# A change to a kernel

A Trainium2 kernel in Tile. Each change is traced through the code before it is run; then its result is given, and at the end why.

## The inputs

From the reference program:

~~~python
kernel_name = 'mk_gnn_resnorm_d4_gnn_r16_1344f4'
~~~

The reference program's inputs, by name, type and shape:

~~~text
x: float32 [3125, 128]
src: int32 [53125]
dst: int32 [53125]
edge_attr_32: float32 [53125, 32]
edge_attr_32_n2: float32 [53125, 32]
edge_type_16: int32 [53125]
edge_type_8: int32 [53125]
L0_gnn_W1: float32 [4, 128, 128]
L0_gnn_b1: float32 [4, 128]
L0_gnn_W2: float32 [4, 128, 128]
L0_gnn_b2: float32 [4, 128]
L1_gnn_W: float32 [8, 128, 128]
L1_gnn_root: float32 [128, 128]
L1_gnn_bias: float32 [128]
L2_gnn_weight: float32 [8, 128, 128]
L2_gnn_comp: float32 [16, 8]
L2_gnn_attn_w1: float32 [320, 128]
L2_gnn_attn_b1: float32 [128]
L2_gnn_attn_w2: float32 [128, 1]
L2_gnn_attn_b2: float32 [1]
L2_gnn_update: float32 [128, 128]
L3_gnn_W: float32 [8, 128, 128]
L3_gnn_bias_term: float32 [8, 128]
L3_gnn_gate_weight: float32 [8, 128, 1]
L3_gnn_gate_bias: float32 [8, 1]
L3_gnn_loop_weight: float32 [128, 128]
~~~

## The kernel

This version passes the check below. Parts that the changes do not touch are left out, as marked.

~~~python
import math
from contextlib import ExitStack
import concourse.bass as bass
import concourse.tile as tile
from concourse import mybir
from concourse._compat import with_exitstack
from concourse.masks import make_identity
F32 = mybir.dt.float32
BF16 = mybir.dt.bfloat16
I32 = mybir.dt.int32
AF = mybir.ActivationFunctionType
OP = mybir.AluOpType
AX = mybir.AxisListType
PE = mybir.EngineType.PE
P = 128
N = 3125
D = 128
E = 53125
NB = (N + P - 1) // P
NP = NB * P
TAIL = N - (NB - 1) * P
BANK = 512
BPB = BANK // P
NCH = (NB + BPB - 1) // BPB
EP = 125
EC = E // EP
NT = (E + NB * (P - 1)) // P
NT = (NT + 7) // 8 * 8
REC = 4
GRP = 8
RB = 2 * BANK
EPS = 1e-5
W = 16
WA = 12
TE = (E + P - 1) // P
FULL = TE - 1
LASTN = E - FULL * P
QR = TE // 4
F16 = mybir.dt.float16
# ... lines 40 to 45 stand in the diff
LINE = N - 9 - 8 * E // P
LATE = [16, 20, 24, 28, 32, 36]
PADDST = 4095
@with_exitstack
def any_order(ctx: ExitStack, tc: tile.TileContext, a: dict, out: bass.AP):
    nc = tc.nc
    R8 = a["L1_gnn_W"].shape[0]
    R16, NBASE = a["L2_gnn_comp"].shape
    NL = a["L0_gnn_W1"].shape[0]
    DE = a["edge_attr_32"].shape[1]
    const = ctx.enter_context(tc.tile_pool(name="const", bufs=1))
    dram = ctx.enter_context(tc.tile_pool(name="dram", bufs=1, space=bass.MemoryType.DRAM))
    psum = ctx.enter_context(tc.tile_pool(name="psum", bufs=1, space=bass.MemoryType.PSUM))
# ... lines 59 to 62 left out
    xtab = [dram.tile([NP, D], F32, name=f"xtab{l}") for l in range(NL)]
# ... lines 64 to 66 left out
    ident = const.tile([P, P], F32, name="ident")
    make_identity(nc, ident)
    iota_row = const.tile([P, P], F32, name="iota_row")
    nc.gpsimd.iota(iota_row, pattern=[[1, P]], base=0, channel_multiplier=0,
                   allow_small_or_imprecise_dtypes=True)
    iota_p = const.tile([P, 1], F32, name="iota_p")
    nc.gpsimd.iota(iota_p, pattern=[[0, 1]], base=0, channel_multiplier=1,
                   allow_small_or_imprecise_dtypes=True)
# ... lines 75 to 78 left out
    eps = const.tile([P, 1], F32, name="eps")
# ... lines 80 to 83 left out
    srcI = const.tile([P, NT], I32, name="srcI")
# ... lines 85 to 95 left out
    def row(ap, n):
        return bass.AP(tensor=ap.tensor, offset=ap.offset, ap=[[0, P], [1, n]])
    with tc.tile_pool(name="bins", bufs=1) as bp:
        raw = {}
        for n_, eng in (("dst", nc.sync), ("src", nc.scalar), ("edge_type_8", nc.sync), ("edge_type_16", nc.scalar)):
# ... lines 101 to 112 left out
        nc.vector.tensor_scalar(blkI, raw["dst"], 7, None, op0=OP.arith_shift_right)
        blk = bp.tile([EP, EC], F32, name="blk")
        nc.vector.tensor_copy(blk, blkI)
        dstf = bp.tile([EP, EC], F32, name="dstf")
        nc.vector.tensor_copy(dstf, raw["dst"])
        nc.vector.tensor_copy(meta[:, :, 0], raw["src"])
# ... lines 119 to 127 left out
        cnt = bp.tile([EP, NB], F32, name="cnt")
        nc.vector.tensor_copy(cnt, rank[:, :, EC - 1])
        before = bp.tile([P, P], F32, name="before")
        nc.vector.tensor_scalar(before, iota_row, iota_p, None, op0=OP.is_gt)
# ... lines 132 to 141 left out
        base = bp.tile([P, NB], F32, name="base")
# ... lines 143 to 155 left out
        nc.vector.scalar_tensor_tensor(rowI, posI, float(NT), tileI, op0=OP.mult, op1=OP.add)
# ... lines 157 to 163 left out
        nc.gpsimd.iota(iota_t, pattern=[[1, NT]], base=0, channel_multiplier=0,
                       allow_small_or_imprecise_dtypes=True)
# ... lines 166 to 171 left out
        W1 = load("W1", [P, NL, D], a["L0_gnn_W1"].rearrange("l i o -> i l o"))
        W2 = load("W2", [P, NL, D], a["L0_gnn_W2"].rearrange("l i o -> i l o"))
# ... lines 174 to 176 left out
        b2 = load("b2", [P, NL * D], row(a["L0_gnn_b2"], NL * D))
        rW = load("rW", [P, R8, D], a["L1_gnn_W"].rearrange("r i o -> i r o"))
        root = load("root", [P, D], a["L1_gnn_root"])
        rbias = load("rbias", [1, D], a["L1_gnn_bias"].rearrange("(a o) -> a o", a=1))
        aw1s = load("aw1s", [P, D], a["L2_gnn_attn_w1"][0:D, :])
        aw1d = load("aw1d", [P, D], a["L2_gnn_attn_w1"][D:2 * D, :])
        aw1e = load("aw1e", [2 * DE, D], a["L2_gnn_attn_w1"][2 * D:2 * D + 2 * DE, :])
        ab1 = load("ab1", [1, D], a["L2_gnn_attn_b1"].rearrange("(a o) -> a o", a=1))
        aw2 = load("aw2", [P, D], row(a["L2_gnn_attn_w2"], D))
        ab2 = load("ab2", [P, 1], row(a["L2_gnn_attn_b2"], 1))
        upd = load("upd", [P, D], a["L2_gnn_update"])
        gW = load("gW", [P, R8, D], a["L3_gnn_W"].rearrange("r i o -> i r o"))
# ... lines 189 to 191 left out
        gloop = load("gloop", [P, D], a["L3_gnn_loop_weight"])
        esrc = load("esrc", [R16, 1], a["src"][0:R16].rearrange("(p o) -> p o", o=1))
        edst = load("edst", [R16, 1], a["dst"][0:R16].rearrange("(p o) -> p o", o=1))
        ea = const.tile([R16, 2 * DE], F32, name="ea")
# ... lines 196 to 205 left out
    gat = ctx.enter_context(tc.tile_pool(name="gat", bufs=8))
    ohp = ctx.enter_context(tc.tile_pool(name="ohp", bufs=6))
    big = ctx.enter_context(tc.tile_pool(name="big", bufs=1))
    wk = ctx.enter_context(tc.tile_pool(name="wk", bufs=2))
    bases = ctx.enter_context(tc.tile_pool(name="bases", bufs=1))
    def blocks(j):
        b0 = j * BPB
# ... lines 213 to 218 left out
        _, v = nc.values_load_multi_w_load_instructions(
            boff[0:1, which, t0:t0 + GRP], engines=[PE], min_val=0, max_val=most,
            skip_runtime_bounds_check_because="a count of at most NB - 1 blocks, times a constant")
        return v
    def gather(dst, table, idx):
        nc.gpsimd.indirect_dma_start(out=dst, out_offset=None, in_=table,
                                     in_offset=bass.IndirectOffsetOnAxis(ap=idx, axis=0))
    def aggregate(table, idx, weight=None, feature_major=False, beside=None):
# ... lines 227 to 230 left out
                xg = gat.tile([P, D], F32, name="xg")
# ... lines 232 to 245 left out
        off = offsets(t0, 1, (NB - 1) * R8)
# ... lines 247 to 250 left out
        off = offsets(t0, 1, (NB - 1) * R8)
# ... lines 252 to 265 left out
    def layer_norm(r, dst, nb):
        s = wk.tile([P, BPB], F32, name="ln_s")
        nc.vector.tensor_reduce(s[:, :nb], r, AX.X, OP.add)
        nc.vector.tensor_scalar(s[:, :nb], s[:, :nb], 1.0 / D, None, op0=OP.mult)
        nc.vector.tensor_tensor(r, r, s[:, :nb].unsqueeze(2).to_broadcast([P, nb, D]), OP.subtract)
        sq = wk.tile([P, BPB, D], F32, name="ln_sq")
        nc.scalar.activation(sq[:, :nb, :], r, AF.Square)
        v = wk.tile([P, BPB], F32, name="ln_v")
        nc.vector.tensor_reduce(v[:, :nb], sq[:, :nb, :], AX.X, OP.add)
        nc.scalar.activation(v[:, :nb], v[:, :nb], AF.Sqrt, bias=eps, scale=1.0 / D)
        nc.vector.reciprocal(v[:, :nb], v[:, :nb])
        nc.vector.tensor_tensor(dst, r, v[:, :nb].unsqueeze(2).to_broadcast([P, nb, D]), OP.mult)
    def transpose_x(j):
        b0, nb = blocks(j)
# ... lines 280 to 283 left out
        b0, nb = blocks(j)
# ... lines 285 to 290 left out
        rows = table.rearrange("(n r) o -> n (r o)", r=w.shape[1])
# ... lines 292 to 298 left out
                to = wk.tile([P, RB], F32, name="to", bufs=2)
# ... lines 300 to 358 left out
        b0, nb = blocks(j)
# ... lines 360 to 366 left out
    ends = []
    for n_, idx in (("xs", esrc), ("xd", edst)):
# ... lines 369 to 387 left out
        b0, nb = blocks(j)
# ... lines 389 to 397 left out
        b0, nb = blocks(j)
# ... lines 399 to 406 left out
    def gated(to, ps):
        nc.vector.tensor_tensor(to, ps, gbias, OP.add)
        pr = wk.tile([P, RB], F32, name="pr", bufs=1)
# ... lines 410 to 421 left out
    for j in range(NCH):
        b0, nb = blocks(j)
        r = residual(j)
        y = wk.tile([P, BPB, D], F32, name="y", bufs=2)
        layer_norm(r[:, :nb], y[:, :nb], nb)
        full = min(nb, NB - 1 - b0)
        if full:
            nc.sync.dma_start(out[b0 * P:(b0 + full) * P, :].rearrange("(b p) d -> p b d", p=P), y[:, :full])
# ... lines 430 to 449 stand in the diff
    identh = keep_.tile([P, P], BF16, name="identh")
    regs = keep_.tile([33, TE], I32, name="regs")
    offs, sto = regs[0:1, :], regs[32:33, :]
    lo, hi = pre["lo"], pre["hi"]
    found = keep_.tile([QR, 1], F32, name="found")
    tmp_ctx = ExitStack()
    tmp = tmp_ctx.enter_context(tc.tile_pool(name="g_tmp", bufs=1, side="right"))
    raw, f = {}, {}
    for n, (name, pad) in enumerate((("dst", PADDST), ("src", 0), ("edge_type_8", 0), ("edge_type_16", 0))):
        eng = (nc.sync, nc.scalar)[n % 2]
# ... lines 460 to 469 left out
    nc.gpsimd.iota(iotah, pattern=[[1, NK]], base=0, channel_multiplier=0, allow_small_or_imprecise_dtypes=True)
    nc.gpsimd.iota(iota, pattern=[[1, 2 * P]], base=0, channel_multiplier=0, allow_small_or_imprecise_dtypes=True)
    at = tmp.tile([1, TE], F32, name="at")
    nc.gpsimd.iota(at, pattern=[[1, TE]], base=0, channel_multiplier=0, allow_small_or_imprecise_dtypes=True)
    line = tmp.tile([1, TE], F32, name="line")
    nc.gpsimd.iota(line, pattern=[[8, TE]], base=LINE, channel_multiplier=0, allow_small_or_imprecise_dtypes=True)
    nc.vector.memset(ones, 1.0)
    def turn(dst, r, copy):
        pt = psum.tile([P, BANK], F32, name="pa", bufs=3)
# ... lines 479 to 482 left out
        f[name] = into if into is not None else tmp.tile([QR, 4, P], F32, name="f_" + name)
# ... lines 484 to 486 left out
    lohi = psum.tile([P, 2, BANK], F32, name="pr", bufs=1)
# ... lines 488 to 490 left out
            nc.tensor.matmul(lohi[0:1, i, k * QR:k * QR + m], f["dst"][:, k, c:c + 1], ident[:QR, :m], start=True, stop=True)
    nc.tensor.matmul(lohi[0:1, 1, TE - 1:TE], f["dst"][:, 3, LASTN - 1:LASTN], ident[:QR, QR - 1:QR], start=True, stop=True)
    fl("src")
    rel = tmp.tile([QR, 4, P], F32, name="rel")
    nc.vector.tensor_tensor(rel, f["dst"], f["dst"][:, :, 0:1].to_broadcast([QR, 4, P]), OP.subtract)
    sbI = tmp.tile([QR, 4, P], I32, name="sbI")
    nc.vector.tensor_scalar(sbI, raw["src"], 7, None, op0=OP.arith_shift_right)
# ... lines 498 to 500 left out
    nc.vector.scalar_tensor_tensor(kb, sb, float(WK), rel, op0=OP.mult, op1=OP.add)
    mod = tmp.tile([QR, 4, P], F32, name="mod")
    nc.vector.scalar_tensor_tensor(mod, sb, -float(P), f["src"], op0=OP.mult, op1=OP.add)
# ... lines 504 to 517 left out
    row = tmp.tile([1, TE], F32, name="row")
# ... lines 519 to 523 left out
    nc.vector.tensor_tensor(same[:, 1:], lo[:, 1:], hi[:, :FULL], OP.is_equal)
    nc.vector.tensor_tensor(row, row, same, OP.mult)
    nc.vector.tensor_scalar(row, row, float(WA), 0.0, op0=OP.add, op1=OP.max)
    nc.vector.tensor_scalar(sto, row, float(WA), None, op0=OP.min)
    def later(i, r):
        t = tmp.tile([P, TE], F32, name="turned", bufs=2)
        turn(t, r, nc.scalar.copy)
        nc.sync.dma_start(keys[:, i, :], t)
# ... lines 532 to 537 stand in the diff
            later(0, rel)
        elif i == 2:
            t8 = fl("edge_type_8", sb)
            later(3, t8)
        elif i == 3:
            nc.vector.scalar_tensor_tensor(mod, rel, float(R8), f["edge_type_8"], op0=OP.mult, op1=OP.add)
            later(1, mod)
        elif i == 4:
# ... lines 546 to 552 left out
    def checks(own):
        first, last = dst0[:, 0, :], dst0[:, 1, :]
# ... lines 555 to 577 left out
        rows = own.tile([1, 1], F32, name="rows")
# ... lines 579 to 584 left out
    xs = []
    def room():
        late_ctx["xs"] = ctx.enter_context(tc.tile_pool(name="g_xs", bufs=1, side="right"))
        late_ctx["wk"] = ctx.enter_context(tc.tile_pool(name="g_wk", bufs=1, side="right"))
        xs.extend(late_ctx["xs"].tile([P, BPB if j < NCH - 1 else NB - BPB * (NCH - 1), 3, D], BF16, name=f"xs{j}")
                  for j in range(NCH))
        nc.vector.memset(xs[NCH - 1], 0.0)
        return late_ctx["wk"]
    def cols(j):
        return j * BANK, min(N, (j + 1) * BANK)
    def values(rowap, engine, bounds):
        _, v = nc.values_load_multi_w_load_instructions(
# ... lines 597 to 609 stand in the diff
    def first_parts(j):
        b0, nb = blocks(j)
        xn = wk.tile([P, BPB, D], F32, name="xn")
# ... lines 613 to 619 stand in the diff
            m = min(P, N - b * P)
# ... lines 621 to 634 stand in the diff
        b0, nb = blocks(j)
        acc = psum.tile([P, BANK], F32, name="acc", bufs=2)
        for s in range(NB):
            for i in range(3):
                nc.tensor.matmul(acc[:, :n], xs[s // BPB][:, s % BPB, i, :], AT[:, s, c0:c1],
                                 start=s == 0 and i == 0, stop=s == NB - 1 and i == 2)
                if (3 * s + i) % 2:
                    yield
        hT = wk.tile([P, BANK], F32, name="hT")
        nc.vector.tensor_copy(hT[:, :n], acc[:, :n])
        yield
        pr = psum.tile([P, 2, BANK], F32, name="pr", bufs=1)
        nc.tensor.matmul(pr[:, 0, :n], W1[l], hT[:, :n], start=True, stop=True)
        yield
        yT = wk.tile([P, BANK], F32, name="yT")
        nc.scalar.activation(yT[:, :n], pr[:, 0, :n], AF.Relu, bias=b1[:, l:l + 1])
        yield
        rows = P if nb > 1 else n
# ... lines 653 to 659 stand in the diff
    sp_ctx = ExitStack()
    def keep(l, j, pr, rows, nb):
        b0 = j * BPB
# ... lines 663 to 669 stand in the diff
        for j in range(NCH):
            b0, nb = blocks(j)
            rows = P if b0 + nb < NB else TAIL
            (nc.sync, nc.scalar)[j % 2].dma_start(xs[j][:rows, :nb], xsd[l][b0 * P:b0 * P + (nb - 1) * P + rows].rearrange(
                "(b p) i d -> p b i d", p=rows))
    with tc.tile_pool(name="g_hot", bufs=4) as hots:
        old = None
        under = []
        for t in range(TE):
            if t % GRP == 0:
                n = min(GRP, TE - t)
                og = values(offs[:, t:t + n], mybir.EngineType.Activation, [low(u) for u in range(t, t + n)])
                sg = values(sto[:, t:t + n], PE, [(0, WA)] * n)
            if t in LATE:
                late(LATE.index(t))
            if t == LATE[-1]:
# ... lines 686 to 697 stand in the diff
            nc.vector.tensor_scalar(ohk, iotah, keyb[:, t:t + 1], None, op0=OP.is_equal)
            ps = psum.tile([P, BANK], F32, name="pa", bufs=3)[:, :NK]
            nc.tensor.matmul(ps, ohs, ohk, start=True, stop=t == 0)
            ps3 = ps.rearrange("p (s w) -> p s w", w=WK)
            if t > 0:
                nc.tensor.matmul(ps3[:, :, 0:1], old[0], old[1].rearrange("p (s w) -> p s w", w=WK)[:, :, bass.ds(sg[t % GRP], 1)],
# ... lines 704 to 709 stand in the diff
            for j in range(NCH):
                if t == last_tile(cols(j)[1]):
                    add_self(j)
                    under.append(dense(0, j, keep))
    with tc.tile_pool(name="g_checks", bufs=1) as own:
        checks(own)
    keep_ctx.close()
    ep = outer.enter_context(tc.tile_pool(name="f_edges", bufs=1))
    edges = ep.tile([P, 4, TE], F32, name="edges")
    nc.scalar.dma_start(edges, keys[:, :, :])
# ... lines 720 to 731 stand in the diff
        rows = P if b0 + nb < NB else TAIL
        xi = last.tile([P, BPB, D], F32, name="xi", bufs=2)
        nc.scalar.dma_start(xi[:rows, :nb, :], a["x"][b0 * P:b0 * P + (nb - 1) * P + rows, :].rearrange(
            "(b p) d -> p b d", p=rows))
        nc.vector.tensor_tensor(xi[:rows, :nb, :], xi[:rows, :nb, :],
                                b2[l][:rows].unsqueeze(1).to_broadcast([rows, nb, D]), OP.add)
        return xi
    last = ctx.enter_context(tc.tile_pool(name="g_last", bufs=1))
    xi = [input_rows(0)]
    def norm(l, j, pr, rows, nb):
        b0 = j * BPB
        if j + 1 < NCH:
# ... lines 744 to 757 stand in the diff
    for k in range(nb):
        nc.vector.bn_stats(st[:, k, :], r[:, k, :])
        nc.vector.bn_aggr(mv[:, k, :], st[:, k, :])
    rs = wk.tile([P, BPB], F32, name="ln_rs", bufs=2)[:rows, :nb]
    nc.scalar.activation(rs, mv[:, :, 1], AF.Sqrt, bias=eps[:rows])
    nc.vector.reciprocal(rs, rs)
    for k in range(nb):
        nc.vector.tensor_scalar(dst[:, k, :], r[:, k, :], mv[:, k, 0:1], rs[:, k:k + 1], op0=OP.subtract, op1=OP.mult)
# ... lines 766 to 773 left out
def in_order(ctx: ExitStack, tc: tile.TileContext, a: dict, out: bass.AP, pre: dict):
    nc = tc.nc
    R8 = a["L1_gnn_W"].shape[0]
    R16, NBASE = a["L2_gnn_comp"].shape
    NL = a["L0_gnn_W1"].shape[0]
    DE = a["edge_attr_32"].shape[1]
    GX = D + R8
    ident, iota, ones, lo = (pre[k] for k in ("ident", "iota", "ones", "lo"))
    dram = ctx.enter_context(tc.tile_pool(name="f_dram", bufs=1, space=bass.MemoryType.DRAM))
    xtab = [dram.tile([NP, D], F32, name=f"fx{l}") for l in range(2)]
    gtab = dram.tile([NP, GX], F32, name="gtab")
# ... lines 785 to 826 stand in the diff
        W2["aw1s"] = load("aw1s", [P, D], a["L2_gnn_attn_w1"][0:D, :])
        W2["aw1d"] = load("aw1d", [P, D], a["L2_gnn_attn_w1"][D:2 * D, :])
        W2["aw1e"] = load("aw1e", [2 * DE, D], a["L2_gnn_attn_w1"][2 * D:2 * D + 2 * DE, :])
        W2["ab1"] = load("ab1", [1, D], a["L2_gnn_attn_b1"].rearrange("(a o) -> a o", a=1))
        W2["aw2"] = load("aw2", [P, D], row(a["L2_gnn_attn_w2"], D))
        W2["ab2"] = load("ab2", [P, 1], row(a["L2_gnn_attn_b2"], 1))
        W2["upd"] = load("upd", [P, D], a["L2_gnn_update"])
        W2["bases"] = load("bases", [P, NBASE, D], a["L2_gnn_weight"].rearrange("b i o -> i b o"))
        W2["gW"] = gW = load("gW", [P, R8, D], a["L3_gnn_W"].rearrange("r i o -> i r o"))
        W2["gb8"] = load("gb8", [R8, D], a["L3_gnn_bias_term"])
        W2["ggb"] = load("ggb", [P, R8], row(a["L3_gnn_gate_bias"], R8))
# ... lines 838 to 847 stand in the diff
        nc.scalar.copy(eaT, pt[:2 * DE, :R16])
# ... lines 849 to 858 stand in the diff
            nc.vector.tensor_reduce(V[:, r:r + 1], gg, AX.X, OP.add)
        nc.vector.tensor_add(gconst, gconst, W2["ggb"])
        rep = W2["rep"] = const.tile([R16, GRP, R16], F32, name="f_rep")
        nc.vector.tensor_copy(rep, ident[:R16, :R16].unsqueeze(1).to_broadcast([R16, GRP, R16]))
        mine = const.tile([GRP, GRP, R16], F32, name="f_mine")
        nc.vector.tensor_copy(mine, ident[:GRP, :GRP].unsqueeze(2).to_broadcast([GRP, GRP, R16]))
        pt = psum.tile([P, P], F32, name="pm", bufs=2)
        nc.tensor.matmul(pt[:, :GRP], mine.rearrange("k q r -> k (q r)"), ident[:GRP, :GRP], start=True, stop=True)
        mask = W2["mask"] = const.tile([P, GRP], F32, name="f_mask")
        nc.scalar.copy(mask, pt[:, :GRP])
        dcol = W2["dcol"] = const.tile([P, W, NBASE], F32, name="f_dcol")
        nc.vector.tensor_copy(dcol, iota[:, :W].unsqueeze(2).to_broadcast([P, W, NBASE]))
    def values(rowap, engine, bounds):
        _, v = nc.values_load_multi_w_load_instructions(
# ... lines 873 to 892 stand in the diff
        nc.tensor.transpose(pt[:, :m], x, ident[:m, :m])
# ... lines 894 to 900 stand in the diff
        b = 0
        def coefficients(t):
            m = min(GRP, TE - t)
            oh = hots(et16, R16, "h16", t)
            pt = psum.tile([P, BANK], F32, name="pr", bufs=1)
            nc.tensor.transpose(pt[:m * R16, :P], oh[:, :m].rearrange("p q r -> p (q r)"), ident)
            ohT = wk.tile([P, P], F32, name="ohT")
            nc.scalar.copy(ohT[:m * R16], pt[:m * R16, :P])
            pc = psum.tile([P, BANK], F32, name="pr", bufs=1)
# ... lines 910 to 914 left out
        for t in range(TE):
# ... lines 916 to 919 left out
            if t % GRP == 0:
                m = min(GRP, TE - t)
                if counted:
                    r8 = hots(et8, R8, "h8" + "ab"[layer == 3], t, cdt)
                    hq = hots(dlq, WQ, "hq" + "ab"[layer == 3], t, cdt)
                else:
                    if t == 0:
                        coefficients(0)
# ... lines 928 to 936 stand in the diff
                nc.vector.tensor_tensor(rg[:, :n], r8[:, t0 % GRP:t0 % GRP + n, :], xg[:, :n, D:GX], OP.mult)
                g = wk.tile([P, 4], F32, name="g")
                nc.vector.tensor_reduce(g[:, :n], rg[:, :n], AX.X, OP.add)
                ready = [(u, xg, rg[:, u % 4, :], g[:, u % 4:u % 4 + 1]) for u in range(t0, t + 1)]
            elif layer == 3:
                ready = []
            else:
                ready = [(t, xg, r8[:, q, :] if counted else None, None)]
            for u, x, r, gate in ready:
# ... lines 946 to 959 left out
                last = u % 4 == 3 or u == TE - 1
# ... lines 961 to 967 left out
                while b < NB and last_tile(min(N, (b + 1) * P)) <= u and (last or not counted):
                    c1 = min(N, (b + 1) * P)
# ... lines 970 to 976 left out
        pb = psum.tile([P, D], F32, name="pm", bufs=2)[:s.shape[2]]
# ... lines 978 to 986 left out
    def finish1(b, blk, s):
        m = s.shape[2]
        xb = rows_of(xtab[0], b)
        pt = psum.tile([P, P], F32, name="pm", bufs=2)
# ... lines 991 to 995 left out
        pb = psum.tile([P, D], F32, name="pm", bufs=2)[:m]
        nc.tensor.matmul(pb, xt, root, start=True, stop=True)
        acc = wk.tile([P, D], F32, name="acc")[:m]
        nc.vector.tensor_tensor(acc, pb, rbias[:m], OP.add)
        for h in range(0, R8, BPB):
            pr = psum.tile([P, BANK], F32, name="pr", bufs=1)[:m]
            for r in range(BPB):
                nc.tensor.matmul(pr[:, r * D:(r + 1) * D], s[:, h + r, :], rW[:, h + r, :], start=True, stop=True)
            for r in range(BPB):
# ... lines 1005 to 1013 stand in the diff
        if t == 120:
            later_weights()
# ... lines 1016 to 1027 stand in the diff
    nc.tensor.matmul(pb[:R16, :D], gT[:, 1, :], W2["aw1d"], start=False, stop=False)
    nc.tensor.matmul(pb[:R16, :D], W2["eaT"], W2["aw1e"], start=False, stop=False)
    nc.tensor.matmul(pb[:R16, :D], ones[0:1, :R16], W2["ab1"], start=False, stop=True)
    eh = const.tile([R16, D], F32, name="f_eh")
    nc.vector.scalar_tensor_tensor(eh, pb[:R16, :D], 0.0, W2["aw2"][:R16, :], op0=OP.max, op1=OP.mult)
# ... lines 1033 to 1037 left out
    pt = psum.tile([P, P], F32, name="pm", bufs=2)
# ... lines 1039 to 1042 left out
    nc.vector.tensor_tensor(bd, W2["mask"].unsqueeze(2).to_broadcast([P, GRP, NBASE]),
                            acr.unsqueeze(1).to_broadcast([P, GRP, NBASE]), OP.mult)
    def finish2(b, blk, s):
        m = s.shape[2]
        xb = rows_of(xtab[1], b)
        xt = turned(xb)
        pd = psum.tile([P, P], F32, name="pm", bufs=2)[:, :m]
        nc.tensor.matmul(pd, ones[:R8, :], cnt[:, blk], start=True, stop=True)
        nc.scalar.copy(cnt[:, blk], zero[:R8].to_broadcast([R8, m]))
# ... lines 1052 to 1058 stand in the diff
        nc.tensor.matmul(pg[:, :R8], xt, W2["V"], start=True, stop=True)
# ... lines 1060 to 1067 stand in the diff
        xt = turned(xb)
        def first(pb):
            nc.tensor.matmul(pb, xt, W2["gloop"], start=True, stop=False)
            nc.tensor.matmul(pb, cnt[:, blk], W2["gb8"], start=False, stop=False)
# ... lines 1072 to 1078 stand in the diff
    pp = ctx.enter_context(tc.tile_pool(name="pre", bufs=1))
    pre = {
        "ident": pp.tile([P, P], F32, name="p_ident"),
        "iota": pp.tile([P, 2 * P], F32, name="p_iota"),
        "ones": pp.tile([P, P], F32, name="p_ones"),
        "lo": pp.tile([1, TE], F32, name="lo"),
        "hi": pp.tile([1, TE], F32, name="hi"),
        "flag": pp.tile([1, 1], I32, name="flag"),
# ... lines 1087 to 1111 left out
~~~

## The check

Each version is built for the chip and then run in the instruction-level simulator with its race detector on. The run must end, and the outputs must be finite and agree with the reference within bounds. A version can fail by a data race, a semaphore race, a deadlock, NaN or inf, wrong values, a read of memory that it has not written, or a refusal by the build. The simulator fills memory that was never written with NaN and refuses most reads of bytes that still belong to an earlier tile. Tile gives a tile its slot at its first write; tiles of one tag take their slots in the order in which the code first writes them, while other ready work may be reordered; a deadlock over slots is found when the kernel is built.

## Change 1, to the kernel above

~~~diff
--- before.py
+++ after.py
@@ -40,6 +40,11 @@
 WK = WA + 1
 NK = NB * WK
 WQ = 40
+B1, B2 = NB - 5, NB - 2
+Z1, Z2 = B1 * P, B2 * P + 1
+EARLY = {1: 16, 2: 16, 3: 20}
+NEAR = max(EARLY.values())
+FROM = {1: B1, 2: B2, 3: B2}
 NR = 8
 DGRP = 16
 DRIFT = 40.0
@@ -430,20 +435,18 @@
         if full < nb:
             nc.sync.dma_start(out[(NB - 1) * P:, :], y[:TAIL, full])
 @with_exitstack
-def gin_layers(ctx: ExitStack, tc: tile.TileContext, a: dict, pre: dict, outer: ExitStack, eps, srcI, xtab):
+def gin_layers(ctx: ExitStack, tc: tile.TileContext, a: dict, pre: dict, outer: ExitStack, eps, idx, xtab, tail, zero_rows, AT, parts, srcrow, start):
     nc = tc.nc
     NL = a["L0_gnn_W1"].shape[0]
     R8 = a["L1_gnn_W"].shape[0]
     ident, iota, ones, flag = (pre[k] for k in ("ident", "iota", "ones", "flag"))
     dram = ctx.enter_context(tc.tile_pool(name="g_dram", bufs=1, space=bass.MemoryType.DRAM))
     psum = ctx.enter_context(tc.tile_pool(name="g_psum", bufs=1, space=bass.MemoryType.PSUM))
-    big = ctx.enter_context(tc.tile_pool(name="g_big", bufs=1, side="right"))
     keep_ctx = ExitStack()
     keep_ = keep_ctx.enter_context(tc.tile_pool(name="g_keep", bufs=1))
     xsd = [dram.tile([NP, 3, D], BF16, name=f"xsd{l}") for l in range(NL - 1)]
     keys = dram.tile([P, 4, TE], F32, name="keys")
     srcs = dram.tile([P, TE], I32, name="srcs")
-    AT = big.tile([P, NB, N + WA], BF16, name="AT")
     places = keep_.tile([P, 2, TE], F32, name="places")
     srcmod, keyb = places[:, 0, :], places[:, 1, :]
     iotah = keep_.tile([P, NK], F16, name="iotah")
@@ -532,6 +535,10 @@
     turnedI = tmp.tile([P, TE], I32, name="turnedI")
     def late(i):
         if i == 0:
+            rowh = tmp.tile([NEAR // 4, 4 * P], F16, name="rowh")
+            nc.vector.tensor_scalar(rowh, f["src"][:NEAR // 4].rearrange("q k p -> q (k p)"), -float(B1 * P), None, op0=OP.add)
+            nc.sync.dma_start(srcrow.rearrange("(q e) -> q e", q=NEAR // 4), rowh)
+            further(nc, f["src"], f["src"])
             turn(turnedI, f["src"], nc.vector.tensor_copy)
             nc.sync.dma_start(srcs[:, :], turnedI)
         elif i == 1:
@@ -597,13 +604,16 @@
             rowap, engines=[engine], min_val=0, max_val=max(b for _, b in bounds),
             skip_runtime_bounds_check_because="the drift of every tile was checked before this path was taken")
         return [x.with_bounds(min_val=b[0], max_val=b[1]) for x, b in zip(v, bounds)]
-    def split(xn, to, nb, rows=P):
-        for i in range(3):
-            if i < 2:
-                nc.scalar.copy(to[:rows, :nb, i, :], xn[:rows, :nb, :])
-                nc.vector.tensor_tensor(xn[:rows, :nb, :], xn[:rows, :nb, :], to[:rows, :nb, i, :], OP.subtract)
-            else:
-                nc.vector.tensor_copy(to[:rows, :nb, i, :], xn[:rows, :nb, :])
+    def split(xn, to, nb, rows=P, rest=None):
+        x = xn[:rows, :nb, :]
+        for i in range(2):
+            y = x if rest is None else rest[:rows, :nb, :]
+            tc.keep_in_program_order(nc.scalar.copy(to[:rows, :nb, i, :], x))
+            yield
+            tc.keep_in_program_order(nc.vector.tensor_tensor(y, x, to[:rows, :nb, i, :], OP.subtract))
+            x = y
+            yield
+        tc.keep_in_program_order(nc.vector.tensor_copy(to[:rows, :nb, 2, :], x))
     def blocks(j):
         b0 = j * BPB
         return b0, min(BPB, NB - b0)
@@ -613,7 +623,9 @@
         rows = P if b0 + nb < NB else TAIL
         nc.sync.dma_start(xn[:rows, :nb, :], a["x"][b0 * P:b0 * P + (nb - 1) * P + rows, :].rearrange(
             "(b p) d -> p b d", p=rows))
-        split(xn, xs[j], nb, rows)
+        for _ in range(6):
+            yield
+        yield from split(xn, xs[j], nb, rows)
     def add_self(j):
         b0, nb = blocks(j)
         for b in range(b0, b0 + nb):
@@ -621,14 +633,14 @@
             o = AT[:, b, b * P:b * P + m]
             nc.vector.tensor_tensor(o, o, identh[:, :m], OP.add)
     W1, W2, b2 = {}, {}, {}
-    def weights(l):
+    def weights(l, eng):
         W1[l] = wk.tile([P, D], F32, name="W1", bufs=2)
-        nc.scalar.dma_start(W1[l], a["L0_gnn_W1"][l])
+        eng.dma_start(W1[l], a["L0_gnn_W1"][l])
         W2[l] = wk.tile([P, D], F32, name="W2", bufs=2)
-        nc.scalar.dma_start(W2[l], a["L0_gnn_W2"][l])
+        eng.dma_start(W2[l], a["L0_gnn_W2"][l])
         b2[l] = wk.tile([P, D], F32, name="b2", bufs=2)
         ap = a["L0_gnn_b2"][l]
-        nc.scalar.dma_start(b2[l], bass.AP(tensor=ap.tensor, offset=ap.offset, ap=[[0, P], [1, D]]))
+        eng.dma_start(b2[l], bass.AP(tensor=ap.tensor, offset=ap.offset, ap=[[0, P], [1, D]]))
     def dense(l, j, finish):
         c0, c1 = cols(j)
         n = c1 - c0
@@ -653,7 +665,7 @@
         for q in range(nb):
             nc.tensor.matmul(pr[:rows, 1, q * P:(q + 1) * P], yT[:, q * P:q * P + rows], W2[l], start=True, stop=True)
         yield
-        finish(l, j, pr[:rows, 1, :nb * D].rearrange("p (q d) -> p q d", d=D), rows, nb)
+        yield from finish(l, j, pr[:rows, 1, :nb * D].rearrange("p (q d) -> p q d", d=D), rows, nb)
     def run(stages):
         for _ in stages:
             pass
@@ -663,7 +675,8 @@
         xn = wk.tile([P, BPB, D], F32, name="xn")
         nc.vector.tensor_tensor(xn[:rows, :nb, :], pr, b2[l][:rows].unsqueeze(1).to_broadcast([rows, nb, D]), OP.add)
         sp = sp_pool.tile([P, BPB, 3, D], BF16, name="sp")
-        split(xn, sp, nb, rows)
+        yield
+        yield from split(xn, sp, nb, rows)
         nc.sync.dma_start(xsd[l][b0 * P:b0 * P + (nb - 1) * P + rows].rearrange("(b p) i d -> p b i d", p=rows),
                           sp[:rows, :nb])
     def back(l):
@@ -686,12 +699,13 @@
                 wk = room()
                 b1 = wk.tile([P, NL], F32, name="b1")
                 with nc.allow_non_contiguous_dma(reason="a few columns"):
-                    nc.scalar.dma_start(b1, a["L0_gnn_b1"].rearrange("l o -> o l"))
-                weights(0)
-                nc.scalar.dma_start(srcI, srcs[:, :])
+                    nc.sync.dma_start(b1, a["L0_gnn_b1"].rearrange("l o -> o l"))
+                weights(0, nc.sync)
+                zero_rows()
+                tc.keep_in_program_order(nc.scalar.dma_start(idx["all"], srcs[:, :]))
                 sp_pool = sp_ctx.enter_context(tc.tile_pool(name="g_parts", bufs=1, side="right"))
-            if t % 8 == 5 and (t - LATE[-1]) // 8 in range(NCH):
-                first_parts((t - LATE[-1]) // 8)
+            if t > LATE[-1] and (t - LATE[-1]) % 9 == 1 and (t - LATE[-1]) // 9 < NCH:
+                under.append(first_parts((t - LATE[-1]) // 9))
             ohs = hots.tile([P, P], BF16, name="ohs")
             nc.vector.tensor_scalar(ohs, iotah[:, :P], srcmod[:, t:t + 1], None, op0=OP.is_equal)
             ohk = hots.tile([P, NK], BF16, name="ohk", bufs=3)
@@ -704,6 +718,9 @@
                                  start=False, stop=True)
             old = (ohs, ohk)
             nc.scalar.copy(AT[:, :, bass.ds(og[t % GRP], WA)], ps3[:, :, :WA])
+            if t == TE - 1:
+                for layer, z in ((1, Z1), (2, Z2)):
+                    tc.keep_in_program_order(nc.vector.tensor_scalar(idx[layer], idx["all"][:, :NEAR], z, None, op0=OP.min))
             for stages in list(under):
                 if next(stages, "done") == "done":
                     under.remove(stages)
@@ -720,12 +737,12 @@
     for stages in under:
         run(stages)
     for l in range(1, NL - 1):
-        weights(l)
+        weights(l, nc.scalar)
         back(l - 1)
         for j in range(NCH):
             run(dense(l, j, keep))
     l = NL - 1
-    weights(l)
+    weights(l, nc.scalar)
     back(l - 1)
     def input_rows(j):
         b0, nb = blocks(j)
@@ -744,14 +761,42 @@
             xi.append(input_rows(j + 1))
         xn = wk.tile([P, BPB, D], F32, name="xn")
         nc.vector.tensor_tensor(xn[:rows, :nb, :], pr, xi[j][:rows, :nb, :], OP.add)
-        y = last.tile([P, BPB, D], F32, name="y")
-        layer_norm(nc, wk, eps, xn[:rows, :nb, :], y[:rows, :nb, :], rows, nb)
-        nc.sync.dma_start(xtab[b0 * P:b0 * P + (nb - 1) * P + rows, :].rearrange("(b p) d -> p b d", p=rows),
-                          y[:rows, :nb, :])
+        if nb > 1:
+            y = last.tile([P, BPB, D], F32, name="y")
+            layer_norm(nc, wk, eps, xn[:, :nb, :], y[:, :nb, :], P, nb)
+            if b0 < B1:
+                nc.sync.dma_start(xtab[b0 * P:(b0 + nb) * P, :].rearrange("(b p) d -> p b d", p=P), y[:, :nb, :])
+            else:
+                for u, v in ((B1, B2), (B2, NB - 1)):
+                    nc.sync.dma_start(xtab[at_row(u):at_row(u) + (v - u) * P, :].rearrange("(b p) d -> p b d", p=P),
+                                      y[:, u - b0:v - b0, :])
+                rest = last.tile([P, BPB, D], F32, name="rest")
+                beside_last.append(split(y, parts[:, :nb, :, :D], nb, rest=rest))
+        else:
+            layer_norm(nc, wk, eps, xn[:rows, :1, :], tail[:, 0:1, :D], rows, 1)
+            nc.sync.dma_start(xtab[at_row(NB - 1):at_row(NB - 1) + TAIL, :], tail[:, 0, :D])
+            small_parts(nc, parts[:rows, B2 - B1 + 1, :, :D], tail[:, 0, :D], xn[:rows, 0, :])
+        if b0 + nb == B1:
+            start()
+        yield
+    beside_last = []
     for j in range(NCH):
-        run(dense(l, j, norm))
+        for k, _ in enumerate(dense(l, j, norm)):
+            if beside_last and k > 3 * NB // 2:
+                next(beside_last[0], None)
+    run(beside_last[0])
     sp_ctx.close()
     return edges
+def at_row(b):
+    return b * P + (b >= B1) + (b >= B2)
+def further(nc, dst, x):
+    nc.vector.scalar_tensor_tensor(dst, x, float(B2 * P), x, op0=OP.is_ge, op1=OP.add)
+    nc.vector.scalar_tensor_tensor(dst, dst, float(B1 * P), dst, op0=OP.is_ge, op1=OP.add)
+def small_parts(nc, to, y, rest):
+    nc.vector.tensor_copy(to[:, 0, :], y)
+    nc.vector.tensor_tensor(rest, y, to[:, 0, :], OP.subtract)
+    nc.vector.tensor_copy(to[:, 1, :], rest)
+    nc.vector.tensor_tensor(to[:, 2, :], rest, to[:, 1, :], OP.subtract)
 def layer_norm(nc, wk, eps, r, dst, rows, nb):
     st = wk.tile([P, BPB, 6], F32, name="ln_st", bufs=2)[:rows, :nb]
     mv = wk.tile([P, BPB, 2], F32, name="ln_mv", bufs=2)[:rows, :nb]
@@ -785,42 +830,103 @@
     own = ctx.enter_context(tc.tile_pool(name="f_own", bufs=1))
     eps = own.tile([P, 1], F32, name="f_eps")
     nc.vector.memset(eps, EPS)
-    srcI = own.tile([P, TE], I32, name="f_srcI")
-    edges = gin_layers(tc, a, pre, ctx, eps, srcI, xtab[0])
+    idx = {n: own.tile([P, w], I32, name=f"f_idx_{n}") for n, w in (("all", TE), (1, NEAR), (2, NEAR))}
+    srcrow = dram.tile([NEAR * P], F16, name="srcrow")
+    width = 2 * (N + WA)
+    words = (NB * width + 63) // 64 * 16
+    arena = ctx.enter_context(tc.tile_pool(name="f_arena", bufs=1, side="right")).tile([P, words], F32, name="arena")
+    AT = arena.bitcast(BF16)[:, :NB * (N + WA)].rearrange("p (s c) -> p s c", s=NB)
+    def view(off, shape, dt):
+        size = math.prod(shape[1:]) * (2 if dt in (BF16, F16) else 4)
+        v = arena[:shape[0], off // 4:(off + size) // 4]
+        if dt != F32:
+            v = v.bitcast(dt)
+        names = "abc"[:len(shape) - 1]
+        return v.rearrange(f"p ({' '.join(names)}) -> p {' '.join(names)}", **{n: k for n, k in zip(names, shape[1:])})
+    def in_row(s, off=0):
+        return (s * width + 63) // 64 * 64 + off
+    QUAD = 4 * GX * 4
+    ring = [view(in_row(s, k * QUAD), [P, 4, GX], F32) for s in range(3) for k in range(2)]
+    sources = view(in_row(3), [P, 16 * P], F16), view(in_row(5), [P, (NEAR - 16) * P], F16)
+    parts = view(in_row(4), [P, NB - B1, 3, GX], BF16)
+    first_hots = [view(in_row(16 + i), [P, EARLY[1] * P], BF16) for i in range(NB - B1)]
+    SUMS = (4 * words - (N + W) * NR * 4) // 64 * 64
+    spots = {"cnt": in_row(5, 2 * (NEAR - 16) * P)}
+    spots["rW"] = spots["cnt"] + 4 * NP
+    spots["gW"] = spots["rW"] + 4 * R8 * D
+    spots["ring"] = spots["gW"] + 4 * R8 * D
+    ring += [view(o, [P, 4, GX], F32) for o in (spots["ring"], in_row(3, 2 * 16 * P), in_row(4, 2 * 3 * GX * (NB - B1)) // 64 * 64 + 64)]
+    assert spots["ring"] + QUAD <= SUMS
+    for i, name in enumerate(("root", "rbias", "aw1s", "aw1d", "aw2", "upd", "gloop")):
+        spots[name] = in_row(i // 3, 2 * QUAD + i % 3 * 4 * D)
+    pcol = own.tile([P, NB - B1], F32, name="f_pcol")
+    nc.gpsimd.iota(pcol, pattern=[[P, NB - B1]], base=0, channel_multiplier=1, allow_small_or_imprecise_dtypes=True)
+    quad_count = [0]
+    tail = own.tile([TAIL, 2, GX], F32, name="f_tail")
+    nc.vector.memset(tail[0:1, 0, :], 0.0)
+    def zero_rows():
+        for table, n in ((xtab[0], D), (xtab[1], D), (gtab, GX)):
+            for z in (Z1, Z2):
+                tc.keep_in_program_order(nc.sync.dma_start(table[z:z + 1, :], tail[0:1, 0, :n]))
+    def gather(dst, table, idx):
+        nc.gpsimd.indirect_dma_start(out=dst, out_offset=None, in_=table,
+                                     in_offset=bass.IndirectOffsetOnAxis(ap=idx, axis=0))
+    def next_quad():
+        quad_count[0] += 1
+        return ring[(quad_count[0] - 1) % len(ring)]
+    def first_rows(layer, table, width):
+        quads = []
+        for t in range(EARLY[layer]):
+            if t % 4 == 0:
+                quads.append(next_quad())
+            gather(quads[-1][:, t % 4, :width], table[:(Z1 if layer == 1 else Z2) + 1, :], idx[min(layer, 2)][:, t:t + 1])
+        return quads
+    quads1 = []
+    def start():
+        quads1.extend(first_rows(1, xtab[0], D))
+        for t, to in ((0, sources[0]), (16, sources[1])):
+            n = to.shape[1]
+            row_ = srcrow[t * P:t * P + n]
+            nc.sync.dma_start(to, bass.AP(tensor=row_.tensor, offset=row_.offset, ap=[[0, P], [1, n]]))
+        for i in range(NB - B1):
+            tc.keep_in_program_order(nc.vector.tensor_scalar(first_hots[i], sources[0], pcol[:, i:i + 1], None, op0=OP.is_equal))
+    edges = gin_layers(tc, a, pre, ctx, eps, idx, xtab[0], tail, zero_rows, AT, parts, srcrow, start)
     dlr, key8, et16, et8 = (edges[:, i, :] for i in range(4))
-    big = ctx.enter_context(tc.tile_pool(name="f_sums", bufs=1, side="right"))
-    gat = ctx.enter_context(tc.tile_pool(name="f_gat", bufs=6, side="right"))
     ohp = ctx.enter_context(tc.tile_pool(name="f_ohp", bufs=6, side="right"))
     const = ctx.enter_context(tc.tile_pool(name="f_const", bufs=1, side="right"))
     wk = ctx.enter_context(tc.tile_pool(name="f_wk", bufs=2, side="right"))
     psum = ctx.enter_context(tc.tile_pool(name="f_psum", bufs=1, space=bass.MemoryType.PSUM))
-    sums = big.tile([P, NP * NR], F32, name="sums")
+    sums = view(SUMS, [P, (N + W) * NR], F32)
     sums3 = sums.rearrange("p (d r) -> p d r", r=NR)
     zero = const.tile([P, 1], F32, name="f_zero")
     nc.vector.memset(zero, 0.0)
-    def clear(b, engine=nc.scalar.copy):
-        engine(sums[:, b * P * NR:(b + 1) * P * NR], zero.to_broadcast([P, P * NR]))
-    clear(0, nc.vector.tensor_copy)
+    def clear(b):
+        c1 = (b + 1) * P if b < NB - 1 else N + W
+        tc.keep_in_program_order(nc.scalar.copy(sums[:, b * P * NR:c1 * NR], zero.to_broadcast([P, (c1 - b * P) * NR])))
+    clear(0)
+    step = pre["hi"]
+    lo4 = lo.rearrange("o (q k) -> o q k", k=4)
+    nc.vector.tensor_tensor(step.rearrange("o (q k) -> o q k", k=4), lo4, lo4[:, :, 0:1].to_broadcast([1, QR, 4]), OP.subtract)
     offs = const.tile([1, TE], I32, name="f_offs")
     nc.vector.tensor_copy(offs, lo)
-    step = const.tile([1, TE], F32, name="f_step")
-    lo4 = lo.rearrange("o (q k) -> o q k", k=4)
-    nc.vector.tensor_tensor(step.rearrange("o (q k) -> o q k", k=4), lo4, lo4[:, :, 0:1].to_broadcast([1, QR, 4]), OP.subtract)
     pt = psum.tile([P, BANK], F32, name="pr", bufs=1)
     nc.tensor.matmul(pt[:, :TE], ones[0:1, :], step, start=True, stop=True)
     dlq = const.tile([P, TE], F32, name="f_dlq")
     nc.vector.tensor_tensor(dlq, dlr, pt[:, :TE], OP.add)
     def load(name, shape, src):
-        t = const.tile(shape, src.dtype, name="f_" + name)
-        nc.sync.dma_start(t, src)
+        t = view(spots[name], shape, F32) if name in spots else const.tile(shape, src.dtype, name="f_" + name)
+        tc.keep_in_program_order(nc.sync.dma_start(t, src))
         return t
     def row(ap, n):
         return bass.AP(tensor=ap.tensor, offset=ap.offset, ap=[[0, P], [1, n]])
     rW = load("rW", [P, R8, D], a["L1_gnn_W"].rearrange("r i o -> i r o"))
     root = load("root", [P, D], a["L1_gnn_root"])
     rbias = load("rbias", [P, D], row(a["L1_gnn_bias"], D))
-    cnt = const.tile([R8, NP], F32, name="f_cnt")
-    nc.vector.memset(cnt, 0.0)
+    cnt = view(spots["cnt"], [R8, NP], F32)
+    for k in range(1):
+        more = const.tile([P, 4, GX], F32, name=f"f_ring{k}")
+        ring.append(more)
+    tc.keep_in_program_order(nc.scalar.copy(cnt, zero[:R8].to_broadcast([R8, NP])))
     W2 = {}
     def later_weights():
         W2["comp"] = load("comp", [R16, NBASE], a["L2_gnn_comp"])
@@ -838,10 +944,24 @@
         W2["gloop"] = load("gloop", [P, D], a["L3_gnn_loop_weight"])
         W2["ends"] = const.tile([2 * R16, 1], I32, name="f_ends")
         for i, name in enumerate(("src", "dst")):
-            nc.sync.dma_start(W2["ends"][i * R16:(i + 1) * R16, :], a[name][0:R16].rearrange("(p o) -> p o", o=1))
+            tc.keep_in_program_order(nc.sync.dma_start(W2["ends"][i * R16:(i + 1) * R16, :], a[name][0:R16].rearrange("(p o) -> p o", o=1)))
+        some = const.tile([2 * R16, 2], F32, name="f_ends_f")
+        nc.vector.tensor_copy(some[:, 0:1], W2["ends"])
+        further(nc, some[:, 1:2], some[:, 0:1])
+        nc.vector.tensor_scalar(some[:, 1:2], some[:, 1:2], float(Z2), None, op0=OP.min)
+        nc.vector.tensor_copy(W2["ends"], some[:, 1:2])
+        nodesI = const.tile([P, 2 * R16], I32, name="f_nodesI")
+        for i, name in enumerate(("src", "dst")):
+            tc.keep_in_program_order(nc.sync.dma_start(nodesI[:, i * R16:(i + 1) * R16], row(a[name], R16)))
+        nodes = const.tile([P, 2 * R16], F32, name="f_nodes")
+        nc.vector.tensor_copy(nodes, nodesI)
+        nc.vector.tensor_scalar(nodes, nodes, -float(B1 * P), None, op0=OP.add)
+        W2["end_hots"] = const.tile([P, NB - B2, 2 * R16], BF16, name="f_end_hots")
+        for i in range(NB - B2):
+            nc.vector.tensor_scalar(W2["end_hots"][:, i, :], nodes, pcol[:, B2 - B1 + i:B2 - B1 + i + 1], None, op0=OP.is_equal)
         ea = const.tile([R16, 2 * DE], F32, name="f_ea")
-        nc.sync.dma_start(ea[:, :DE], a["edge_attr_32"][0:R16, :])
-        nc.sync.dma_start(ea[:, DE:], a["edge_attr_32_n2"][0:R16, :])
+        tc.keep_in_program_order(nc.sync.dma_start(ea[:, :DE], a["edge_attr_32"][0:R16, :]))
+        tc.keep_in_program_order(nc.sync.dma_start(ea[:, DE:], a["edge_attr_32_n2"][0:R16, :]))
         eaT = W2["eaT"] = const.tile([2 * DE, R16], F32, name="f_eaT")
         pt = psum.tile([P, P], F32, name="pm", bufs=2)
         nc.tensor.transpose(pt[:2 * DE, :R16], ea, ident[:R16, :R16])
@@ -849,10 +969,10 @@
         V = W2["V"] = const.tile([P, R8], F32, name="f_V")
         gconst = W2["gconst"] = const.tile([P, R8], F32, name="f_gconst")
         for r in range(R8):
-            gg = wk.tile([P, D], F32, name="gg")
-            nc.sync.dma_start(gg, row(a["L3_gnn_gate_weight"][r], D))
-            gb = wk.tile([P, D], F32, name="gb")
-            nc.sync.dma_start(gb, row(a["L3_gnn_bias_term"][r], D))
+            gg = wk.tile([P, D], F32, name="xb", bufs=4)
+            tc.keep_in_program_order(nc.sync.dma_start(gg, row(a["L3_gnn_gate_weight"][r], D)))
+            gb = wk.tile([P, D], F32, name="xb", bufs=4)
+            tc.keep_in_program_order(nc.sync.dma_start(gb, row(a["L3_gnn_bias_term"][r], D)))
             nc.vector.tensor_tensor(gb, gb, gg, OP.mult)
             nc.vector.tensor_reduce(gconst[:, r:r + 1], gb, AX.X, OP.add)
             nc.vector.tensor_tensor(gg, gW[:, r, :], gg, OP.mult)
@@ -873,20 +993,29 @@
             rowap, engines=[engine], min_val=0, max_val=max(b for _, b in bounds),
             skip_runtime_bounds_check_because="the drift of every tile was checked before this path was taken")
         return [x.with_bounds(min_val=b[0], max_val=b[1]) for x, b in zip(v, bounds)]
-    def gather(dst, table, idx):
-        nc.gpsimd.indirect_dma_start(out=dst, out_offset=None, in_=table,
-                                     in_offset=bass.IndirectOffsetOnAxis(ap=idx, axis=0))
     def hots(keys_, n, name, t, dt=F32):
         m = min(GRP, TE - t)
         oh = wk.tile([P, GRP, n], dt, name=name)
         nc.vector.tensor_tensor(oh[:, :m], iota[:, :n].unsqueeze(1).to_broadcast([P, m, n]),
                                 keys_[:, t:t + m].unsqueeze(2).to_broadcast([P, m, n]), OP.is_equal)
         return oh
+    tables = [xtab[0], xtab[1], gtab]
     def rows_of(table, b):
-        m = min(P, N - b * P)
+        if b == NB - 1:
+            return tail[:, tables.index(table) % 2, :D]
         t = wk.tile([P, D], F32, name="xb", bufs=4)
-        nc.sync.dma_start(t[:m], table[b * P:b * P + m, :D])
-        return t[:m]
+        nc.sync.dma_start(t, table[at_row(b):at_row(b) + P, :D])
+        return t
+    def keep_rows(table, b, y):
+        m = y.shape[0]
+        nc.sync.dma_start(table[at_row(b):at_row(b) + m, :], y)
+        if b >= B2:
+            rest = wk.tile([P, GX], F32, name="rest", bufs=1)
+            small_parts(nc, parts[:m, b - B1, :, :y.shape[1]], y, rest[:m, :y.shape[1]])
+    def new_rows(layer, name, m, width):
+        if m == P:
+            return wk.tile([P, 1, width], F32, name=name)
+        return tail[:, layer % 2:layer % 2 + 1, :width]
     def turned(x):
         m = x.shape[0]
         pt = psum.tile([P, P], F32, name="pm", bufs=2)
@@ -894,7 +1023,7 @@
         t = wk.tile([P, P], F32, name="xT", bufs=3)
         nc.scalar.copy(t[:, :m], pt[:, :m])
         return t[:, :m]
-    def relational(layer, table, width, finish, beside=lambda t: None):
+    def relational(layer, quads, table, width, finish, beside=lambda t: None):
         counted = layer in (1, 3)
         cgroups = {}
         cdt = BF16 if layer == 1 else F32
@@ -928,9 +1057,29 @@
                     if t + GRP < TE:
                         coefficients(t + GRP)
             q = t % GRP
-            if t % 4 == 0:
-                xg = gat.tile([P, 4, GX], F32, name="xg")
-            gather(xg[:, t % 4, :width], table, srcI[:, t:t + 1])
+            if t < EARLY[layer]:
+                xg = quads[t // 4]
+                near = range(FROM[layer], NB)
+                if layer == 1:
+                    missing = [h[:, t * P:(t + 1) * P] for h in first_hots]
+                elif t % 4 == 0:
+                    four = wk.tile([P, NB - B2, 4 * P], BF16, name="late_hots")
+                    for i in range(NB - B2):
+                        nc.vector.tensor_scalar(four[:, i, :], sources[t // 16][:, t % 16 * P:(t % 16 + 4) * P],
+                                                pcol[:, B2 - B1 + i:B2 - B1 + i + 1], None, op0=OP.is_equal)
+                if layer > 1:
+                    missing = [four[:, i, t % 4 * P:(t % 4 + 1) * P] for i in range(NB - B2)]
+                px = psum.tile([P, GX], F32, name="pm", bufs=2)
+                for b_, h in zip(near, missing):
+                    m = P if b_ < NB - 1 else TAIL
+                    for i in range(3):
+                        nc.tensor.matmul(px[:, :width], h[:m], parts[:m, b_ - B1, i, :width],
+                                         start=b_ == near[0] and i == 0, stop=b_ == NB - 1 and i == 2)
+                nc.vector.tensor_tensor(xg[:, t % 4, :width], xg[:, t % 4, :width], px[:, :width], OP.add)
+            else:
+                if t % 4 == 0:
+                    xg = next_quad()
+                gather(xg[:, t % 4, :width], table[:N + 2, :], idx["all"][:, t:t + 1])
             if layer == 3 and t % 4 == min(4, TE - t // 4 * 4) - 1:
                 t0, n = t - t % 4, t % 4 + 1
                 rg = wk.tile([P, 4, R8], F32, name="rg")
@@ -1005,9 +1154,9 @@
                 v = wk.tile([P, D], F32, name="acc")[:m]
                 nc.vector.scalar_tensor_tensor(v, pr[:, r * D:(r + 1) * D], ci[:, h + r:h + r + 1], acc, op0=OP.mult, op1=OP.add)
                 acc = v
-        y = wk.tile([P, 1, D], F32, name="y")[:m]
+        y = new_rows(1, "y", m, D)
         normed(acc, xb, y)
-        nc.sync.dma_start(xtab[1][blk, :], y[:, 0, :])
+        keep_rows(xtab[1], b, y[:, 0, :])
     def beside1(t):
         if t == 0:
             clear(1)
@@ -1016,12 +1165,18 @@
         for b in range(2, NB):
             if t == max(1, first_tile(b * P) - GRP):
                 clear(b)
-    relational(1, xtab[0][:N, :], D, finish1, beside1)
+    relational(1, quads1, xtab[0], D, finish1, beside1)
     g = const.tile([2 * R16, D], F32, name="f_xe")
-    gather(g, xtab[1][:N, :], W2["ends"])
+    gather(g, xtab[1][:Z2 + 1, :], W2["ends"])
+    quads2 = first_rows(2, xtab[1], D)
     gT = const.tile([P, 2, R16], F32, name="f_xeT")
     pt = psum.tile([P, P], F32, name="pm", bufs=2)
-    nc.tensor.transpose(pt[:, :2 * R16], g, ident[:2 * R16, :2 * R16])
+    nc.tensor.matmul(pt[:, :2 * R16], g, ident[:2 * R16, :2 * R16], start=True, stop=False)
+    for b in range(B2, NB):
+        m = P if b < NB - 1 else TAIL
+        for i in range(3):
+            nc.tensor.matmul(pt[:, :2 * R16], parts[:m, b - B1, i, :D], W2["end_hots"][:m, b - B2, :],
+                             start=False, stop=b == NB - 1 and i == 2)
     nc.vector.tensor_copy(gT.rearrange("p e r -> p (e r)"), pt[:, :2 * R16])
     pb = psum.tile([P, D], F32, name="pm", bufs=2)
     nc.tensor.matmul(pb[:R16, :D], gT[:, 0, :], W2["aw1s"], start=True, stop=False)
@@ -1052,7 +1207,7 @@
         xd = wk.tile([P, P], F32, name="xd")[:, :m]
         nc.vector.tensor_tensor(xd, xt, pd, OP.mult)
         pb = by_relation(s, W2["bases"], lambda pb: nc.tensor.matmul(pb, xd, W2["upd"], start=True, stop=False))
-        yg = wk.tile([P, 1, GX], F32, name="yg")[:m]
+        yg = new_rows(2, "yg", m, GX)
         normed(pb, xb, yg[:, :, :D])
         xt = turned(yg[:, 0, :D])
         pg = psum.tile([P, P], F32, name="pm", bufs=2)[:m]
@@ -1060,8 +1215,8 @@
         gs = wk.tile([P, R8], F32, name="gs")[:m]
         nc.vector.tensor_tensor(gs, pg[:, :R8], W2["gconst"][:m], OP.add)
         nc.scalar.activation(yg[:, 0, D:], gs, AF.Sigmoid)
-        nc.sync.dma_start(gtab[blk, :], yg[:, 0, :])
-    relational(2, xtab[1][:N, :], D, finish2)
+        keep_rows(gtab, b, yg[:, 0, :])
+    relational(2, quads2, xtab[1], D, finish2)
     def finish3(b, blk, s):
         m = s.shape[2]
         xb = rows_of(gtab, b)
@@ -1072,7 +1227,7 @@
         y = wk.tile([P, 1, D], F32, name="y")[:m]
         normed(by_relation(s, W2["gW"], first), xb, y)
         nc.sync.dma_start(out[blk, :], y[:, 0, :])
-    relational(3, gtab[:N, :], GX, finish3)
+    relational(3, first_rows(3, gtab, GX), gtab, GX, finish3)
 @with_exitstack
 def gnn_kernel(ctx: ExitStack, tc: tile.TileContext, a: dict, out: bass.AP):
     nc = tc.nc
~~~

### Trace

1. The diff in order:
- Constants: B1=20, B2=23, Z1=2560, Z2=2945, EARLY, NEAR=20, FROM.
- `gin_layers`: AT comes from outside; `big` is gone.
- `late(0)`: `rowh` F16 goes to DRAM `srcrow`; `further` shifts `f["src"]`.
- `split`, `first_parts`, `keep`, `norm` become generators, some instructions kept in program order.
- `weights` takes an engine; `zero_rows` writes six DRAM rows; `idx["all"]`, `idx[1]`, `idx[2]` replace `srcI`.
- `norm` writes shifted rows, `parts` and `tail`, and calls `start`.
- `in_order`: one `arena` holds AT, later ring, parts, sources, hots, sums, cnt and weights.
- `relational`: early tiles add missing rows by matmul into tag `pm`.
- The ends gather, `rows_of`, `keep_rows`, `new_rows` follow the shifted tables.

2. Index map. `at_row(19)`=2432, so blocks 0 to 19 end at row 2559, and row 2560 is Z1. `at_row(20)`=2561, blocks 20 to 22 end at 2944, and row 2945 is Z2. `at_row(23)`=2946, `at_row(24)`=3074, and its 53 rows end at 3126. `further` gives x+2 for x>=2944 and x+1 for 2560<=x<2944, agreeing. `table[:N + 2]` is 3127 rows of 3200. Minimums with Z1 and Z2 send later rows to the zero row, inside `table[:Z+1]`.

3. Are the zero rows written first? `memset(tail[0:1, 0, :], 0.0)` precedes `gin_layers`; `zero_rows` runs at t=36 and covers 136 columns for `gtab`. Block 24's norm overwrites `tail` only afterwards, a tracked dependency. This closes.

4. F16 exactness. `rowh` holds src-2560, from -2560 to 564. Nonnegative values below 2048 are exact in F16, and rounding a value below -2048 leaves it negative. Comparison with `pcol` 0..639 is safe. `rowh` is computed before `further` alters `f["src"]`, and `mod` read it earlier. The loading lines behind `f["src"]` are left out; the row layout q,(k p) is consistent with `lo.rearrange("o (q k)", k=4)`.

5. Do arena views strike AT while it is still read? A row is 6274 bytes. `start()` runs when b0+nb=20, so columns below 2560 are finished. Quads 0 and 1 end at byte 4352 (column 2176); sources[0] and hots take 4096 bytes (columns below about 2080). `parts` starts at in_row(4)=25152, 4080 bytes, columns 28 to 2068. Chunks j=5 and j=6 read columns 2560 onward. Disjoint, and anything nearer is ordered by the tile's access history.

6. Do views strike each other? in_row(3)=18880: sources[0] to 22976, ring[7] to 25152, which is parts' start. Parts end at 29232; ring[8] is 29248 to 31424, equal to in_row(5). sources[1] ends at 32448, where cnt begins; rW 45248, gW 49344, ring[6] 53440 to 55616. words=39216, 156864 bytes; SUMS=56320, sums end at 156832. Small weights in rows 0 to 2 end by byte 5888 of 6274. first_hots span 100416 to 129600, inside sums for nodes 1378 to 2290, but are read only for t<16, while those blocks are cleared much later. Closed.

7. sums shrank from NP to N+W. Does a WQ=40 window overrun it? `key8` is windowed per tile, and sums' 16×8=128 columns match W; `cnt`, the natural user of `hq`, keeps NP=3200. The slicing lines are left out; an offset of at most N ends at 3141, which `clear(24)` covers.

8. `first_parts` and tag `xn`, one buffer in `g_wk`. Starts fall at t=37, 46, ... 91. The generator of j=0 issues its DMA at 37, yields six times, then copy 43, subtract 44, copy 45, subtract 46, last copy 47. Generator j=1 issues its DMA into a new `xn` at 46, before the copy at 47 in program order. Does that deadlock? The new DMA waits for the old tile's release, which waits for the Vector copy. For its data that copy needs only the subtract at 46; the DMA is on sync and is not itself kept. No edge from the Vector copy back to the DMA is visible, so the wait ends, provided the ordering helper does not bind unrelated queues.

9. Is xs complete before dense(0,0) reads it? Writes of j finish at t=47+9j, the last at 101. Even with dense starting near t=70, it issues two matmuls a trip and reaches xs[6] about 36 trips later, at 106. Earlier chunks have larger margins. Closed.

10. `beside_last`: j=5's norm appends `split(y, parts[:, :4], 4, rest=rest)`, then its five steps run for k>37, which exhausts it ahead of `run(beside_last[0])`. `rest` takes the differences, so y stays intact for its DMAs. Three BF16 terms reconstruct the fp32 row closely. Block 24 goes to parts index 4 on 53 partitions, and the readers use `[:m]` with m=53. No unwritten partition enters.

11. Early tiles in `relational`. Layer 1 uses 16 tiles, four quads, blocks 20 to 24. At t=16, `next_quad` has count 4; ring length went 9 to 10, and both give index 4. Layer 2 uses blocks 23 and 24 with `sources[0]`; layer 3 at t=16 uses `sources[1][:, 0:512]`, exactly its width. `px` is 136 fp32, 544 bytes, one bank; its first matmul has start=True, as the Trainium skill's PSUM page demands to clear the written bits. Vector reads one PSUM input and one SBUF input, which is legal.

12. `tail` slots: layer 1 reads 0 and writes 1, layer 2 reads 1 and writes 0, layer 3 reads 0. `keep_rows` fills parts for b>=23, width 136 for gtab, before layer 3 reads it. The ends matmul has the same structure over blocks 23 and 24 with one open group; `g.T` comes first with start=True.

13. Space. The last phase swaps sums, gat, cnt and several weights (roughly 140 KB) for 156864 bytes, plus late_hots 4096 and one ring tile 2176. That is growth near 20 KB. Tiles in left-out lines prevent a full sum; the visible ones give something near 200 KB against about 208 KiB. This stays open.

14. Forecast: index maps, overlays, writes before reads, and PSUM groups close. The riskiest new access is reuse of AT bytes while dense still runs, closed by the column ranges of step 5. Remaining doubts are build space and the one-buffer `xn` overlap. A pass is the likeliest result.

Verdict before the run: it passes the check (chance of passing: 72 in 100).

### Result

The version passed the check. It also gave the right result on a Trainium2 chip.

## Why change 1 passed

A near version produced NaN or inf:

~~~text
NonfiniteError: ln_st_8069 has 52 nonfinite elements, 6.770833333333333%
~~~

From that version to this one:

~~~diff
--- before.py
+++ after.py
@@ -436,5 +436,5 @@
             nc.sync.dma_start(out[(NB - 1) * P:, :], y[:TAIL, full])
 @with_exitstack
-def gin_layers(ctx: ExitStack, tc: tile.TileContext, a: dict, pre: dict, outer: ExitStack, eps, idx, xtab, tail, zero_rows, AT, parts, srcrow, prepare, start):
+def gin_layers(ctx: ExitStack, tc: tile.TileContext, a: dict, pre: dict, outer: ExitStack, eps, idx, xtab, tail, zero_rows, AT, parts, srcrow, start):
     nc = tc.nc
     NL = a["L0_gnn_W1"].shape[0]
@@ -777,6 +777,4 @@
             nc.sync.dma_start(xtab[at_row(NB - 1):at_row(NB - 1) + TAIL, :], tail[:, 0, :D])
             small_parts(nc, parts[:rows, B2 - B1 + 1, :, :D], tail[:, 0, :D], xn[:rows, 0, :])
-        if b0 + nb == B1 - BPB:
-            prepare()
         if b0 + nb == B1:
             start()
@@ -884,5 +882,7 @@
             gather(quads[-1][:, t % 4, :width], table[:(Z1 if layer == 1 else Z2) + 1, :], idx[min(layer, 2)][:, t:t + 1])
         return quads
-    def prepare():
+    quads1 = []
+    def start():
+        quads1.extend(first_rows(1, xtab[0], D))
         for t, to in ((0, sources[0]), (16, sources[1])):
             n = to.shape[1]
@@ -891,7 +891,5 @@
         for i in range(NB - B1):
             tc.keep_in_program_order(nc.vector.tensor_scalar(first_hots[i], sources[0], pcol[:, i:i + 1], None, op0=OP.is_equal))
-    quads1 = []
-    edges = gin_layers(tc, a, pre, ctx, eps, idx, xtab[0], tail, zero_rows, AT, parts, srcrow, prepare,
-                       lambda: quads1.extend(first_rows(1, xtab[0], D)))
+    edges = gin_layers(tc, a, pre, ctx, eps, idx, xtab[0], tail, zero_rows, AT, parts, srcrow, start)
     dlr, key8, et16, et8 = (edges[:, i, :] for i in range(4))
     ohp = ctx.enter_context(tc.tile_pool(name="f_ohp", bufs=6, side="right"))
~~~

The change lays new views over AT while the last layer still reads AT. The weakest place is `sources` and `first_hots`.

Row 3 of AT starts at byte 18822. `sources[0]` starts at 18880 and takes 4096 bytes, so it covers columns 29 to 2076. `first_hots` similarly passes column 2048. Those columns belong to `dense(l, 4, ...)`, which reads 2048 to 2559. The line `if b0 + nb == B1:` holds `start()` back until that chunk's matmuls are traced; chunks 5 and 6 read from 2560 on.

The near version called `prepare()` under `if b0 + nb == B1 - BPB:`, after chunk 3, which ends with block 15. Chunk 4 then read F16 source numbers as BF16 weights: -2560 becomes -2^83, whose square exceeds fp32.

The message fits. `bn_stats` writes 128 × 6 = 768 values for one block, and 52 of 768 is 6.77%. Row 3 spoils 29 nodes of block 16; 52 is likely two variances in 26 of them.

The deciding rule comes from the code and the message: Tile orders the overwrite and the later read as traced, so no race is reported, but the values read are the new ones.

The trace in hindsight. Step 5 decided it: it put the sources and hots "columns below about 2080" and let chunks 5 and 6 read "columns 2560 onward". Recounted last columns are 2076 for `sources[0]` and 2206 for the quads of row 1. Step 5's fallback, "ordered by the tile's access history", would not have protected the data: in the near version the order held and AT was still lost. The pass settles the space doubt of step 13 and the `xn` overlap of step 8. Steps 4, 7 and 13 rested on left-out lines; step 9's start "near t=70" was an estimate.

To carry over. When new views are laid over a live matrix in one and the same tile, convert each view's bytes, alignment padding included, to that matrix's columns, and check that every reader of those columns is traced before the first overwrite; tracked ordering does not keep the old values.
